# A change to a kernel

A Trainium2 kernel in raw Bass. Each change is traced through the code before it is run; then its result is given, and at the end why.

## The inputs

From the reference program:

~~~python
kernel_name = 'mk_adaln_attn_ffn_d2_seqx_r8_b4e510'
~~~

The reference program's inputs, by name, type and shape:

~~~text
x: float32 [4, 256, 256]
fside_BxSxS_0: float32 [4, 256, 256]
cond_512: float32 [4, 64]
L0_cond_w: float32 [256]
L0_cond_u: float32 [256]
L0_attn_Wq: float32 [256, 256]
L0_attn_bq: float32 [256]
L0_attn_Wk: float32 [256, 256]
L0_attn_bk: float32 [256]
L0_attn_Wv: float32 [256, 256]
L0_attn_bv: float32 [256]
L0_attn_Wo: float32 [256, 256]
L0_attn_bo: float32 [256]
L0_cond2_w: float32 [256]
L0_cond2_u: float32 [256]
L0_ffn_weight: bfloat16 [256, 256]
L1_cond_w: float32 [256]
L1_cond_u: float32 [256]
L1_attn_w_project: float32 [768, 256]
L1_attn_w_out: float32 [256, 256]
L1_cond2_w: float32 [256]
L1_cond2_u: float32 [256]
L1_ffn_wg_router: float32 [32, 256]
L1_ffn_w_gate: float32 [32, 256, 176]
L1_ffn_w_up: float32 [32, 256, 176]
L1_ffn_w_down: float32 [32, 176, 256]
L1_ffn_ws_gate: float32 [256, 352]
L1_ffn_ws_up: float32 [256, 352]
L1_ffn_ws_down: float32 [352, 256]
~~~

## The kernel

This version passes the check below. Parts that the changes do not touch are left out, as marked.

~~~python
from contextlib import ExitStack
import concourse.bass as bass
from concourse import mybir
P = 128
F32 = mybir.dt.float32
F32R = mybir.dt.float32r
BF16 = mybir.dt.bfloat16
I32 = mybir.dt.int32
U32 = mybir.dt.uint32
ACT = mybir.ActivationFunctionType
ALU = mybir.AluOpType
AX = mybir.AxisListType
B, T, C, TD = 4, 256, 256, 64
TOK = B * T
NC = C // P
NT = TOK // P
# ... lines 17 to 26 left out
E, TOPK, F, FS = 32, 6, 176, 352
CAP = 2 * (TOK * TOPK // E)
CT = CAP // P
GT = T // P
GROUPS = NT // GT
ROWS = E * CAP
# ... lines 33 to 36 left out
RINGE = 4
LEFT = C
WEIGHTS = C + 1
RW = C + 1 + E
# ... lines 41 to 46 left out
def build(nc, A, out):
    ctx = ExitStack()
    with ctx:
# ... lines 50 to 54 left out
        def sem(name):
            if name not in sems:
                sems[name] = ctx.enter_context(nc.semaphore(name))
            return sems[name]
        x = sb("x", [P, NC, TOK])
        side = sb("side", [P, NC, TOK])
        c_all = sb("c_all", [P, NC, TOK])
        sig = sb("sig", [P, NC, TOK])
        ek = sb("ek", [P, 2, NC, TOK])
        ratio = sb("ratio", [P, CONDS, NC, TOK])
# ... lines 65 to 88 left out
        S = ps("S", [P, HPT, 512])
# ... lines 90 to 92 left out
        w8raw = sb("w8raw", [P, NC, C], BF16)
        w8 = sb("w8", [P, NC, C], BF16)
# ... lines 95 to 100 left out
        x8m = sb("x8m", [P, NC, TOK])
        x8 = sb("x8", [P, NC, TOK], BF16)
        y8 = sb("y8", [P, NC, TOK], BF16)
        w_router = sb("w_router", [P, NC, E])
        ws_gu = sb("ws_gu", [P, NC, 2, FS])
        ws_d = sb("ws_d", [P, FST, C])
        tri_b = sb("tri_b", [P, P], BF16)
        ones_b = sb("ones_b", [P, P], BF16)
        expert_of = sb("expert_of", [P, E])
        logit_max = sb("logit_max", [P, NT])
        logit = sb("logit", [P, NT, E])
        score = sb("score", [P, NT, E])
        score_sum = sb("score_sum", [P, 2, NT])
        top_w = sb("top_w", [P, NT, 8])
        top_e = sb("top_e", [P, NT, 8], U32)
        top_ef = sb("top_ef", [P, NT, 8])
        w_sum = sb("w_sum", [P, 2, NT])
        mask_b = sb("mask_b", [P, NT, E], BF16)
        place = sb("place", [P, NT, TOPK])
        valid = sb("valid", [P, NT, TOPK])
        slot = sb("slot", [P, 3, NT, TOPK])
        slot_i = sb("slot_i", [P, NT, TOPK], U32)
        left = sb("left", [P, NT])
        mask = sb("mask", [P, NT, E])
        y_weight = sb("y_weight", [P, RINGE, CT])
        y_token = sb("y_token", [P, RINGE, CT], U32)
        sg = sb("sg", [P, 2, 512])
        early = ExitStack()
        def sb_early(name, shape, dt=F32):
            return early.enter_context(nc.sbuf_tensor(name, shape, dt))
        prob = sb_early("prob", [P, RING, 2, 3 * P])
        eu = sb_early("eu", [P, 2, 2, NC, T])
        fwd = sb_early("fwd", [P, 2, NC, T])
        fwd_s = sb_early("fwd_s", [P, 2, NC, T])
        both = sb_early("both", [P, 2, NC, T])
        nd = sb_early("nd", [P, 2, NC, T])
        rden = sb_early("rden", [P, 2, NC, T])
        wq = [sb_early(f"wq{l}", [P, NC, C]) for l in range(2)]
        wk = [sb_early(f"wk{l}", [P, NC, C]) for l in range(2)]
        wv = [sb_early(f"wv{l}", [P, NC, C]) for l in range(2)]
        wo = [sb_early(f"wo{l}", [P, NC, C]) for l in range(2)]
        early.close()
        wgu_s = sb("wgu_s", [P, 2, 2, NC, GU])
        xgT = sb("xgT", [P, 2, 2, NC, CAP])
        hidden_f = sb("hidden_f", [P, 2, 2, CAP])
        x_tok = sb("x_tok", [P, NT, RW])
        def over(t, lo, *shape):
            names = "abcd"[:len(t.shape) - 1]
            flat = t[tuple([slice(None)] * len(t.shape))].rearrange(f"p {' '.join(names)} -> p ({' '.join(names)})")
            n = 1
            for d in shape:
                n *= d
            names = "abcd"[:len(shape)]
            return flat[:, lo:lo + n].rearrange(f"p ({' '.join(names)}) -> p {' '.join(names)}",
                                                **dict(zip(names, shape)))
        w8f = over(c_all, 0, NC, C)
        w8m = over(c_all, NC * C, NC, C)
        chosen = over(prob, 0, NT, TOPK, E)
        base = over(side, 0, NT, C)
        hs = over(probT, 0, FST, 512)
        xg = over(ratio, 0, RINGE, CT, RW)
        wgu = over(ratio, RINGE * CT * RW, RINGE, NC, GU)
        wd = over(x8m, 0, RINGE, 2, C)
# ... lines 164 to 169 stand in the diff
        def ratios_of(L, b, last):
            n = 1 + 2 * b + L * (2 * B)
            if L == 0:
                return ((1, b, n, 1), (2, 0, n + 1, 0)) if last else ((0, b + 1, n, 1), (1, b, n + 1, 0))
            return ((3, b, n, 1),) if last else ((2, b + 1, n, 1), (3, b, n + 1, 0))
        AT = (dict(key=0, den=1, forward=2, backward=2, refine=3, done=3, bonus=1, num=2, inverse=2),
              dict(key=4, den=5, forward=6, backward=6, refine=7, done=7, bonus=5, num=6, inverse=6))
        RESIDUAL_AT = 2
        SCORING, PLACING = 13, 6
        def settle(eng, who):
            eng.sem_inc(sem(f"settled_{who}"), 1)
        def fast(ap):
            return ap.bitcast(F32R)
        def tok(b):
            return bass.ds(b * T, T)
        @block.sync
        def _(eng):
            eng.dma_start(vec[:, :], A["vec"]).then_inc(sem("vec_in"), 16)
            eng.dma_start(cond[:, :, :], A["cond"].rearrange("(o b) t -> o b t", o=1).broadcast_to([P, B, TD])).then_inc(sem("cond_in"), 16)
            eng.dma_start(x[:, :, :], A["x"]).then_inc(sem("x_in"), 16)
            eng.dma_start(side[:, :, 0:T], A["side"][:, :, 0:T]).then_inc(sem("side_in"), 16)
            eng.dma_start(side[:, :, T:], A["side"][:, :, T:]).then_inc(sem("side_rest_in"), 16)
            eng.dma_start(w8raw[:, :, :], A["w8"]).then_inc(sem("w8_in"), 16)
            eng.dma_start(ident[:, :], A["ident"]).then_inc(sem("const_in"), 16)
            eng.dma_start(ident_b[:, :], A["ident_b"]).then_inc(sem("const_in"), 16)
            eng.dma_start(causal_b[:, :], A["causal"]).then_inc(sem("const_in"), 16)
            for l in range(2):
                for n, w in (("wq", wq), ("wk", wk), ("wv", wv), ("wo", wo)):
                    eng.dma_start(w[l][:, :, :], A[f"{n}{l}"]).then_inc(sem(f"w{l}_in"), 16)
            for n, t in (("w_router", w_router), ("ws_gu", ws_gu), ("ws_d", ws_d), ("tri", tri_b), ("ones", ones_b),
                         ("expert_of", expert_of), ("left", left)):
                eng.dma_start(t[tuple([slice(None)] * len(t.shape))], A[n]).then_inc(sem("moe_in"), 16)
            eng.wait_ge(sem("zeros_made"), 1)
            n = 4
            flat = xe_rows.rearrange("(n p r) c -> n p r c", n=n, p=P)
# ... lines 205 to 210 stand in the diff
                eng.dma_start(wgu[:, j, :, :], A["wgu"][bass.ds(e, 1)].rearrange("e p k n -> (e p) k n"))\
                   .then_inc(sem(f"wgu_in{j}"), 16)
                if not first:
                    eng.wait_ge(sem("down_mm"), e - RINGE + 1)
                eng.dma_start(wd[:, j, :, :], A["wd"][bass.ds(e, 1)].rearrange("e p k n -> (e p) k n"))\
                   .then_inc(sem(f"wd_in{j}"), 16)
            def load_rows(e, j, first):
                if not first:
                    eng.wait_ge(sem("y_to"), 2 * (e - RINGE + 1))
                    eng.wait_ge(sem("x_turned"), NC * (e - RINGE + 1))
                eng.dma_start(xg[:, j, :, :], xe_rows[bass.ds(e * CAP, CAP), :].rearrange("(t p) c -> p t c", p=P))\
                   .then_inc(sem(f"xg_in{j}"), 16)
            eng.wait_ge(sem("c3_made"), B)
            for j in range(RINGE):
                load_weights(j, j, True)
            eng.wait_ge(sem("scattered"), 16 * NT * TOPK)
            for j in range(RINGE):
                load_rows(j, j, True)
            for t in range(NT):
                eng.wait_ge(sem("base_made"), t + 1)
                eng.dma_start(out[t * P:(t + 1) * P, :], base[:, t, :]).then_inc(sem("base_stored"), 16)
            with eng.Fori(0, E // RINGE - 1, 1) as g:
# ... lines 233 to 239 stand in the diff
            eng.memset(x8m[:, 0, :], 0.0).then_inc(sem("zeros_made"), 1)
            def bonus(b, n, buf):
                eng.wait_ge(sem("bonus_exp"), n + 1)
                settle(eng, "pool")
                eng.tensor_tensor(eu[:, buf, 1, :, :], eu[:, buf, 0, :, :], side[:, :, tok(b)], ALU.mult)\
                   .then_inc(sem("bonus_made"), 1)
            def numerator(n, buf):
                eng.wait_ge(sem("bonus_made"), n + 1)
                if not (isinstance(n, int) and n == 0):
                    eng.wait_ge(sem("ratio_made"), n)
                eng.wait_ge(sem("backward"), 2 * n + 2)
                settle(eng, "pool")
                eng.tensor_tensor(nd[:, 1, :, :], both[:, 1, :, :], eu[:, buf, 1, :, :], ALU.add)\
                   .then_inc(sem("num_made"), 1)
            def normalise(L, v, j):
                eng.wait_ge(sem(f"rtotal_{L}"), v + 1)
                settle(eng, "pool")
                for h in range(2):
                    for st, cols in HALVES:
                        p = prob[:, j % RING, h, cols]
                        ins = eng.tensor_scalar(p, p, rtotal[:, j % RING, st, h:h + 1], 1.0, ALU.mult, ALU.mult)
                ins.then_inc(sem(f"normal_{L}"), 1)
            eng.wait_ge(sem("side_in"), 16)
            bonus(0, 0, 0)
            numerator(0, 0)
            eng.wait_ge(sem("amax_w"), 1)
            eng.partition_all_reduce(gmax[:, 1:2], amax_w[:, :], P, bass.bass_isa.ReduceOp.max)\
               .then_inc(sem("gmax_w"), 1)
            def attention(L):
                for v in range(LAG - 1):
                    normalise(L, v, v)
                def batch(b, last):
                    for j in range(PAIRS):
                        if j < PAIRS - LAG + 1 or not last:
                            normalise(L, b * PAIRS + j + LAG - 1, j + LAG - 1)
                        for r, (i, bb, n, buf) in enumerate(ratios_of(L, b, last)):
                            if j == AT[r]["bonus"]:
                                bonus(bb, n, buf)
                            if j == AT[r]["num"]:
                                numerator(n, buf)
                with eng.Fori(0, B - 1, 1) as b:
                    batch(b, False)
                batch(B - 1, True)
            attention(0)
            eng.wait_ge(sem("amax_x"), B)
            eng.partition_all_reduce(amax_x[:, 1, :], amax_x[:, 0, :], P, bass.bass_isa.ReduceOp.max)\
               .then_inc(sem("gmax_x"), 1)
            for b in range(B):
                eng.wait_ge(sem("y8_made"), b + 1)
                eng.tensor_tensor(x[:, :, tok(b)], x[:, :, tok(b)], y8[:, :, tok(b)], ALU.add).then_inc(sem("x_res_8"), 1)
            attention(1)
            eng.wait_ge(sem("slots_zeroed"), 64)
            for t in range(NT):
                eng.wait_ge(sem("weights_made"), t // GT + 1)
                eng.wait_ge(sem("slots_made"), t // GT + 1)
                eng.wait_ge(sem("x_tok_made"), t + 1)
                for k in range(TOPK):
# ... lines 297 to 318 stand in the diff
            eng.activation(tf[:, :], tf[:, :], ACT.Sigmoid).then_inc(sem("tf_made"), 1)
            eng.wait_ge(sem("x_in"), 16)
            eng.activation(sig[:, :, :], x[:, :, :], ACT.Sigmoid).then_inc(sem("sig_made"), 1)
            eng.preload_act_table_set("natural_log_exp_and_others")
            eng.wait_ge(sem("vec_in"), 16)
            eng.activation(ew[:, :], vec[:, V_W:V_W + CONDS * NC], ACT.Exp).then_inc(sem("ew_made"), 1)
            eng.wait_ge(sem("ew_made"), 1)
            eng.activation(dw[:, :], ew[:, :], ACT.Exp, scale=-1.0).then_inc(sem("dw_made"), 1)
            eng.wait_ge(sem("k_capped"), 1)
            eng.activation(ek[:, 0, :, 0:T], ek[:, 1, :, 0:T], ACT.Exp).then_inc(sem("k_exp"), 1)
            def bonus_exp(n, buf):
                eng.wait_ge(sem("bonus_arg"), n + 1)
                eng.activation(eu[:, buf, 0, :, :], eu[:, buf, 1, :, :], ACT.Exp).then_inc(sem("bonus_exp"), 1)
            def inverse(n):
                eng.wait_ge(sem("den_capped"), n + 1)
                eng.activation(rden[:, 1, :, :], rden[:, 0, :, :], ACT.Ln).then_inc(sem("den_ln"), 1)
                eng.wait_ge(sem("den_ln"), n + 1)
                eng.activation(rden[:, 1, :, :], rden[:, 1, :, :], ACT.Exp, scale=-1.0).then_inc(sem("den_inv"), 1)
            bonus_exp(0, 0)
            eng.wait_ge(sem("k_capped"), 2)
            eng.activation(ek[:, 0, :, T:], ek[:, 1, :, T:], ACT.Exp).then_inc(sem("k_exp"), 1)
            inverse(0)
            def exps(L, v, j, first):
                eng.wait_ge(sem(f"max_{L}"), v + 1)
                if not (first and j < RING):
                    eng.wait_ge(sem(f"turned_{L}"), v - RING + 1)
                for h in range(2):
                    for st, cols in HALVES:
                        ins = eng.activation(prob[:, j % RING, h, cols], S[:, 2 * (j % 2) + h, cols], ACT.Exp,
                                             bias=negmax[:, j % RING, st, h:h + 1],
                                             accum_out=total[:, j % RING, st, h:h + 1])
                ins.then_inc(sem(f"exp_{L}"), 1)
            def turned_out(L, v, j):
                eng.wait_ge(sem(f"turned_{L}"), v + 1)
                eng.activation(probT[:, j % 2, :, :], TB[:, :, 0:3 * P], ACT.Copy).then_inc(sem(f"turned_out_{L}"), 1)
            def o_out(L, b, c, first):
                eng.wait_ge(sem(f"pv_{L}"), b * PAIRS + 4 * c + 4)
                if c == 0 and not first:
                    eng.wait_ge(sem(f"y_mm_{L}"), b)
                bias = vec[:, V_BV + c:V_BV + c + 1] if L == 0 else 0.0
                eng.activation(o_sb[:, c, :], OB[:, 0:T], ACT.Identity, bias=bias)\
# ... lines 360 to 411 left out
            sigmoid_x(0, B - 1)
            eng.wait_ge(sem("inv8"), 2)
            for b in range(B):
                eng.activation(c_all[:, :, tok(b)], c_all[:, :, tok(b)], ACT.Copy, scale=inv8[:, 0:1])\
                   .then_inc(sem("x8_scaled"), 1)
            eng.wait_ge(sem("scale_ab"), 1)
            for b in range(B + 1):
                if b < B:
                    eng.wait_ge(sem("lin8_mm"), b + 1)
                    eng.activation(y8[:, :, tok(b)], S[:, b, :].rearrange("p (c t) -> p c t", c=NC), ACT.Copy,
                                   scale=scale_ab[:, 0:1]).then_inc(sem("y8_made"), 1)
                if b:
                    sigmoid_x(8, b - 1)
            eng.preload_act_table_set("natural_log_exp_and_others")
            attention(1)
            sigmoid_x(1, B - 1)
            for q in range(GROUPS):
                tiles = slice(q * GT, (q + 1) * GT)
                eng.wait_ge(sem("logit_made"), q + 1)
                eng.activation(score[:, tiles, :], logit[:, tiles, :], ACT.Exp).then_inc(sem("score_exp"), 1)
                for t in range(q * GT, (q + 1) * GT):
                    eng.wait_ge(sem("x_tok_mm"), t + 1)
                    eng.activation(x_tok[:, t, 0:C], TB[:, t % 2, 0:C], ACT.Copy).then_inc(sem("x_tok_made"), 1)
            for n in range(TOK // 512 * FST):
                rows = slice(0, min(P, FS - n % FST * P))
                eng.wait_ge(sem("shared_mm"), n + 1)
                if n >= 2:
                    eng.wait_ge(sem("shared_h"), n - 1)
                eng.activation(sg[rows, n % 2, :], S[rows, n % 2 * 2, :], ACT.Silu).then_inc(sem("shared_silu"), 1)
                if n % FST == FST - 1:
                    for t in range(n // FST * 4, n // FST * 4 + 4):
                        eng.wait_ge(sem("base_mm"), t + 1)
                        eng.activation(base[:, t, :], TB[:, t % 2, 0:C], ACT.Copy).then_inc(sem("base_made"), 1)
            def silu(e, j, first):
                eng.wait_ge(sem("gu_mm"), e + 1)
                if not (first and j < 2):
                    eng.wait_ge(sem("h_made"), 2 * (e - 1))
                eng.activation(sil[:, j % 2, :], S[:, 0, 0:CAP], ACT.Silu).then_inc(sem("silu_made"), 1)
                eng.activation(sg[FH:, j % 2, 0:CAP], S[0:FH, 2, 0:CAP], ACT.Silu).then_inc(sem("silu_made"), 1)
            def rows_high(e, j):
# ... lines 452 to 462 stand in the diff
                ins.then_inc(sem("y_out"), 1)
            rows_high(0, 0)
            def group(g, first, last):
                for j in range(RINGE):
                    e = g * RINGE + j
                    if not (last and j == RINGE - 1):
# ... lines 469 to 480 stand in the diff
                for c in range(NC):
                    for k in range(NC):
                        ins = eng.matmul(dst[:, c * T:(c + 1) * T], w[:, k, c * P:(c + 1) * P], cst[:, k, :],
                                         start=k == 0, stop=k == NC - 1)
                ins.then_inc(sem(n_out), 1)
            def q_mm(L, b, first):
                if first:
                    eng.wait_ge(sem(f"w{L}_in"), 64)
                if not first:
                    eng.wait_ge(sem("ratio_made"), 2 * b + 2 * B * L)
                elif L:
                    eng.wait_ge(sem("c_ready_1"), 1)
                else:
                    eng.wait_ge(sem("ratio_made"), 1)
                if not first:
                    eng.wait_ge(sem(f"v_out_{L}"), b)
                    if not (isinstance(b, int) and b == 1):
                        eng.wait_ge(sem(f"x_res_{L}"), b - 1)
                project(PJ, wq[L], f"q_mm_{L}")
            def k_mm(L, b):
                eng.wait_ge(sem(f"q_out_{L}"), b + 1)
                project(PJ, wk[L], f"k_mm_{L}")
            def v_mm(L, b, t):
                if t == 0:
                    eng.wait_ge(sem(f"k_out_{L}"), b + 1)
                for k in range(NC):
                    ins = eng.matmul(PJ[:, t * C:(t + 1) * C], cst[:, k, t * P:(t + 1) * P], wv[L][:, k, :],
                                     start=k == 0, stop=k == NC - 1)
                if t == SPL - 1:
                    ins.then_inc(sem(f"v_mm_{L}"), 1)
            def y_mm(L, b, c, last):
                if c == 0:
                    eng.wait_ge(sem(f"o_out_{L}"), NC * (b + 1))
                    if last:
                        eng.wait_ge(sem(f"x_res_{L}"), b)
                    else:
                        eng.wait_ge(sem(f"v_out_{L}"), b + 2)
                for k in range(NC):
                    ins = eng.matmul(PJ[:, c * T:(c + 1) * T], wo[L][:, k, c * P:(c + 1) * P], o_sb[:, k, :],
                                     start=k == 0, stop=k == NC - 1)
# ... lines 521 to 609 left out
            def logits(q):
# ... lines 611 to 615 left out
                for t in range(q * GT, (q + 1) * GT):
                    for k in range(NC):
                        ins = eng.matmul(PJ[:, t * E:(t + 1) * E], c_all[:, k, t * P:(t + 1) * P], w_router[:, k, :],
# ... lines 619 to 626 left out
            def places(q):
# ... lines 628 to 630 left out
                t, cols = q * GT, slice(q * GT * E, (q + 1) * GT * E)
                eng.matmul(OB[:, cols], tri_b[:, :], mask_b[:, t:t + GT, :].rearrange("p t e -> p (t e)"),
                           start=True, stop=False)
                for before in range(t):
                    eng.matmul(OB[:, cols], ones_b[:, :], mask_b[:, before:before + 1, :].broadcast_to([P, GT, E]),
                               start=False, stop=False)
                for n in range(1, GT):
                    ins = eng.matmul(OB[:, (t + n) * E:(t + GT) * E], ones_b[:, :],
                                     mask_b[:, t + n - 1:t + n, :].broadcast_to([P, GT - n, E]), start=False,
# ... lines 640 to 651 left out
            def shared_out(h):
                for t in range(4 * h, 4 * h + 4):
                    if t >= 2:
                        eng.wait_ge(sem("base_made"), t - 1)
                    else:
                        eng.wait_ge(sem("x_tok_made"), NT)
# ... lines 658 to 661 left out
                    for f in range(FST):
                        rows = min(P, FS - f * P)
                        ins = eng.matmul(TB[:, t % 2, 0:C], hs[0:rows, f, (t - 4 * h) * P:(t - 4 * h + 1) * P],
# ... lines 665 to 678 left out
            def turn_rows(e, j, g, first):
                eng.wait_ge(sem(f"xg_in{j % RINGE}"), 16 * (g + 1))
                for k in range(NC):
                    if first:
                        eng.wait_ge(sem("base_made"), NT)
                    else:
                        eng.wait_ge(sem("x_lo"), NC * (e - 1) + k + 1)
                    for t in range(CT):
# ... lines 687 to 704 left out
            def down(e, j, g, first):
                eng.wait_ge(sem(f"wd_in{j}"), 16 * (g + 1))
                eng.wait_ge(sem("h_made"), 2 * e + 2)
                if not first:
                    eng.wait_ge(sem("y_out"), e)
                for t in range(CT):
                    dst = PJ[:, t * C:(t + 1) * C] if t < 2 else OB[:, 0:C]
# ... lines 712 to 725 left out
            with eng.Fori(1, E // RINGE - 1, 1) as g:
                group(g, False, False)
            group(E // RINGE - 1, False, True)
            down(E - 1, RINGE - 1, E // RINGE - 1, False)
        @block.vector
        def _(eng):
            eng.wait_ge(sem("cond_in"), 16)
            eng.tensor_reduce(tf[:, :], cond[:, :, :], AX.X, ALU.add).then_inc(sem("tf_sum"), 1)
# ... lines 734 to 737 left out
            eng.tensor_scalar(half_tf[:, :], tf[:, :], 0.5, 0.5, ALU.mult, ALU.add).then_inc(sem("tf_parts"), 1)
            eng.tensor_scalar(neg_out_tf[:, :], tf[:, :], -0.2, -0.8, ALU.mult, ALU.add).then_inc(sem("tf_parts"), 1)
            eng.wait_ge(sem("dw_made"), 1)
            eng.wait_ge(sem("tf_parts"), 2)
            eng.tensor_tensor(decay[:, :, :], dw[:, :].rearrange("p (n o) -> p n o", o=1).broadcast_to([P, CONDS * NC, B]),
                              half_tf[:, :].rearrange("p (o b) -> p o b", o=1).broadcast_to([P, CONDS * NC, B]), ALU.mult)\
               .then_inc(sem("decay_made"), 1)
            eng.wait_ge(sem("decay_made"), 1)
            eng.tensor_scalar(decay_p[:, :, :], decay[:, :, :], 1.0, None, ALU.add).then_inc(sem("decay_parts"), 1)
            eng.tensor_scalar(decay_m[:, :, :], decay[:, :, :], -1.0, 1.0, ALU.mult, ALU.add).then_inc(sem("decay_parts"), 1)
            eng.wait_ge(sem("decay_parts"), 2)
            eng.tensor_tensor(decay_q[:, :, :], decay_p[:, :, :], decay_m[:, :, :], ALU.mult).then_inc(sem("decay_q"), 1)
            def bonus_arg(i, b, n, buf):
                if not (isinstance(n, int) and n < 2):
                    eng.wait_ge(sem("num_made"), n - 1)
                for c in range(NC):
                    ins = eng.tensor_scalar(eu[:, buf, 1, c, :], side[:, c, tok(b)],
                                            vec[:, V_U + i * NC + c:V_U + i * NC + c + 1], 30.0, ALU.add, ALU.min)
                ins.then_inc(sem("bonus_arg"), 1)
            def scan_forward(i, b, n, kv):
                for c in range(NC):
                    d = decay[:, i * NC + c, bass.ds(b, 1)].broadcast_to([P, T])
                    ins = eng.tensor_tensor_scan(fwd[:, kv, c, :], d, ek[:, kv, c, tok(b)], 0.0, ALU.mult, ALU.add)
                ins.then_inc(sem("forward"), 1)
                eng.wait_ge(sem("forward"), 2 * n + kv + 1)
                for c in range(NC):
                    eng.tensor_scalar(last[:, kv, c:c + 1], fwd[:, kv, c, T - 1:T], decay[:, i * NC + c, bass.ds(b, 1)],
                                      None, ALU.mult)
                for c in range(NC):
                    ins = eng.tensor_scalar(fwd_s[:, kv, c, :], fwd[:, kv, c, :], decay_q[:, i * NC + c, bass.ds(b, 1)],
                                            None, ALU.mult)
                ins.then_inc(sem("scaled"), 1)
            def scan_backward(i, b, n, kv):
                eng.wait_ge(sem("scaled"), 2 * n + kv + 1)
                if kv and not (isinstance(n, int) and n == 0):
                    eng.wait_ge(sem("num_made"), n)
                for c in range(NC):
                    d = decay[:, i * NC + c, bass.ds(b, 1)].broadcast_to([P, T])
                    ins = eng.tensor_tensor_scan(both[:, kv, c, ::-1], d, fwd_s[:, kv, c, ::-1],
                                                 last[:, kv, c:c + 1], ALU.mult, ALU.add)
                ins.then_inc(sem("backward"), 1)
            def denominator(n, buf):
                eng.wait_ge(sem("backward"), 2 * n + 1)
                eng.wait_ge(sem("bonus_exp"), n + 1)
                eng.tensor_tensor(nd[:, 0, :, :], both[:, 0, :, :], eu[:, buf, 0, :, :], ALU.add)\
# ... lines 783 to 796 left out
            def gate(b, n, sigmoid, nsig):
                eng.wait_ge(sem(sigmoid), nsig)
                eng.wait_ge(sem("newton"), 2 * n + 2)
                eng.scalar_tensor_tensor(rden[:, 1, :, :], sig[:, :, tok(b)], neg_out_tf[:, bass.ds(b, 1)],
                                         rden[:, 0, :, :], ALU.mult, ALU.mult).then_inc(sem("gated"), 1)
            def next_input(L, b, n, ngate):
                eng.wait_ge(sem("gated"), ngate)
                eng.wait_ge(sem("num_made"), n + 1)
                if not (isinstance(b, int) and b == 0):
# ... lines 806 to 808 left out
            def apply(dst, i, b, done, sigmoid, nsig, nratio):
                eng.wait_ge(sem(sigmoid), nsig)
                eng.wait_ge(sem("ratio_made"), nratio)
                eng.scalar_tensor_tensor(dst, sig[:, :, tok(b)], neg_out_tf[:, bass.ds(b, 1)],
# ... lines 813 to 840 left out
            def q_out(L, b, first):
# ... lines 842 to 844 left out
                for c in range(NC):
                    for par in range(2):
                        bias = vec[:, V_BQ + c:V_BQ + c + 1] if L == 0 else 0.0
                        ins = eng.tensor_scalar(q_sb[:, 2 * c + par, :], PJ[:, c * T:(c + 1) * T], bias,
                                                vec[:, V_MASK + par:V_MASK + par + 1], ALU.add, ALU.mult)
# ... lines 850 to 859 left out
            def residual(L, b):
                eng.wait_ge(sem(f"y_mm_{L}"), b + 1)
                for c in range(NC):
                    bias = vec[:, V_BO + c:V_BO + c + 1] if L == 0 else 0.0
                    ins = eng.scalar_tensor_tensor(x[:, c, tok(b)], PJ[:, c * T:(c + 1) * T], bias,
                                                   x[:, c, tok(b)], ALU.add, ALU.add)
                ins.then_inc(sem(f"x_res_{L}"), 1)
            def quantise(dst, v, m, name, count):
# ... lines 868 to 872 left out
                eng.tensor_tensor(v, v, m, ALU.add).then_inc(sem(name), 1)
# ... lines 874 to 896 left out
                    for j in range(PAIRS):
                        v = b * PAIRS + j
                        if j < PAIRS - LAG or not last:
                            maxima(L, v + LAG, j + LAG)
                        if j < PAIRS - LAG + 1 or not last:
                            totals(L, v + LAG - 1, j + LAG - 1)
                        if j == RESIDUAL_AT and not first:
                            residual(L, b - 1)
                        for r, (i, bb, n, buf) in enumerate(ratios_of(L, b, last)):
                            if j == AT[r]["key"]:
                                bonus_arg(i, bb, n, buf)
                                scan_forward(i, bb, n, 0)
                            if j == AT[r]["den"]:
                                scan_backward(i, bb, n, 0)
                                denominator(n, buf)
                            if j == AT[r]["forward"]:
                                scan_forward(i, bb, n, 1)
                            if j == AT[r]["backward"]:
                                scan_backward(i, bb, n, 1)
                            if j == AT[r]["refine"]:
                                refine(n)
                                if i == 2 * L and not last:
                                    gate(bb, n, *(("sig_made", 1), ("sig_8", bb + 1))[L])
                            if j == AT[r]["done"]:
                                if i == 2 * L and not last:
                                    next_input(L, bb, n, bb + 1 if L == 0 else B + bb)
                                else:
                                    make_ratio(i, bb, n)
                        if j == PAIRS - LAG - 1 and not last:
                            q_out(L, b + 1, False)
                    if last:
                        for done in range(B - 1):
                            condition(L, done)
                        residual(L, b)
                        condition(L, b)
                batch(0, True, False)
                with eng.Fori(1, B - 1, 1) as b:
                    batch(b, False, False)
                batch(B - 1, False, True)
            attention(0)
            eng.wait_ge(sem("gmax_x"), 1)
            eng.tensor_reduce(gmax[:, 0:1], amax_x[:, 1, :], AX.X, ALU.max).then_inc(sem("gmax_all"), 1)
            scale_of(0, "gmax_all")
            eng.tensor_tensor(scale_ab[:, :], scale8[:, 0:1], scale8[:, 1:2], ALU.mult).then_inc(sem("scale_ab"), 1)
            eng.wait_ge(sem("slots_zeroed"), 64)
            for b in range(B):
                eng.wait_ge(sem("x8_scaled"), b + 1)
                quantise(x8[:, :, tok(b)], c_all[:, :, tok(b)], x8m[:, :, tok(b)], "x8q", 3 * b)
            eng.wait_ge(sem("v_mm_0"), B)
            apply(cst[:, :, :], 2, 0, "c_ready_1", "sig_8", 1, 2 * B + 1)
            attention(1)
            lg = PJ[:, 0:NT * E].rearrange("p (t e) -> p t e", t=NT)
            def along(v, n):
                return v.rearrange("p (t o) -> p t o", o=1).broadcast_to([P, GT, n])
            def choose(q):
                tiles, at = range(q * GT, (q + 1) * GT), SCORING * q
                g = slice(q * GT, (q + 1) * GT)
                eng.wait_ge(sem("logit_mm"), q + 1)
                eng.tensor_reduce(logit_max[:, g], lg[:, g, :], AX.X, ALU.max).then_inc(sem("scoring"), 1)
                eng.wait_ge(sem("scoring"), at + 1)
                eng.tensor_tensor(logit[:, g, :], lg[:, g, :], along(logit_max[:, g], E), ALU.subtract)\
                   .then_inc(sem("logit_made"), 1)
                eng.wait_ge(sem("score_exp"), q + 1)
                eng.tensor_reduce(score_sum[:, 0, g], score[:, g, :], AX.X, ALU.add).then_inc(sem("scoring"), 1)
                eng.wait_ge(sem("scoring"), at + 2)
                eng.reciprocal(score_sum[:, 1, g], score_sum[:, 0, g]).then_inc(sem("scoring"), 1)
                eng.wait_ge(sem("scoring"), at + 3)
                eng.tensor_tensor(score[:, g, :], score[:, g, :], along(score_sum[:, 1, g], E), ALU.mult)\
                   .then_inc(sem("scoring"), 1)
                eng.wait_ge(sem("scoring"), at + 4)
                for t in tiles:
                    ins = eng.max(top_w[:, t, :], score[:, t, :])
                ins.then_inc(sem("scoring"), 1)
                eng.wait_ge(sem("scoring"), at + 5)
                for t in tiles:
                    ins = eng.max_index(top_e[:, t, :], top_w[:, t, :], score[:, t, :])
                ins.then_inc(sem("scoring"), 1)
                eng.wait_ge(sem("scoring"), at + 6)
                eng.tensor_copy(top_ef[:, g, :], top_e[:, g, :]).then_inc(sem("scoring"), 1)
                eng.wait_ge(sem("scoring"), at + 7)
                for t in tiles:
                    ins = eng.tensor_tensor(chosen[:, t, :, :],
                                            expert_of[:, :].rearrange("p (o e) -> p o e", o=1).broadcast_to([P, TOPK, E]),
                                            top_ef[:, t, 0:TOPK].rearrange("p (k o) -> p k o", o=1)
                                            .broadcast_to([P, TOPK, E]), ALU.is_equal)
                ins.then_inc(sem("scoring"), 1)
                eng.wait_ge(sem("scoring"), at + 8)
                eng.tensor_reduce(mask[:, g, :], chosen[:, g, :, :].rearrange("p t k e -> p t e k"), AX.X, ALU.add)\
# ... lines 985 to 987 left out
                eng.tensor_reduce(w_sum[:, 0, g], top_w[:, g, 0:TOPK], AX.X, ALU.add).then_inc(sem("scoring"), 1)
                eng.wait_ge(sem("scoring"), at + 10)
                eng.tensor_scalar(w_sum[:, 1, g], w_sum[:, 0, g], 1e-20, None, ALU.add).then_inc(sem("scoring"), 1)
# ... lines 991 to 993 left out
                eng.tensor_tensor(mask[:, g, :], mask[:, g, :], along(w_sum[:, 0, g], E), ALU.mult)\
# ... lines 995 to 997 left out
                eng.tensor_tensor(x_tok[:, g, WEIGHTS:WEIGHTS + E], mask[:, g, :], score[:, g, :], ALU.mult)\
                   .then_inc(sem("weights_made"), 1)
            def place_group(q):
                g, at = slice(q * GT, (q + 1) * GT), PLACING * q
                eng.wait_ge(sem("place_mm"), q + 1)
                for t in range(q * GT, (q + 1) * GT):
                    ins = eng.tensor_tensor(chosen[:, t, :, :], chosen[:, t, :, :],
                                            OB[:, t * E:(t + 1) * E].rearrange("p (o e) -> p o e", o=1)
                                            .broadcast_to([P, TOPK, E]), ALU.mult)
                ins.then_inc(sem("placing"), 1)
                eng.wait_ge(sem("placing"), at + 1)
                eng.tensor_reduce(place[:, g, :], chosen[:, g, :, :], AX.X, ALU.add).then_inc(sem("placing"), 1)
                eng.wait_ge(sem("placing"), at + 2)
                eng.tensor_scalar(valid[:, g, :], place[:, g, :], float(CAP), None, ALU.is_lt).then_inc(sem("placing"), 1)
                eng.wait_ge(sem("placing"), at + 3)
                eng.tensor_tensor(slot[:, 0, g, :], place[:, g, :], valid[:, g, :], ALU.mult).then_inc(sem("placing"), 1)
                eng.tensor_scalar(slot[:, 2, g, :], valid[:, g, :], -float(ROWS), float(ROWS), ALU.mult, ALU.add)\
                   .then_inc(sem("placing"), 1)
                eng.wait_ge(sem("placing"), at + 5)
                eng.scalar_tensor_tensor(slot[:, 1, g, :], top_ef[:, g, 0:TOPK], float(CAP), slot[:, 0, g, :],
                                         ALU.mult, ALU.add).then_inc(sem("placing"), 1)
                eng.wait_ge(sem("placing"), at + PLACING)
                eng.tensor_tensor(slot_i[:, g, :], slot[:, 1, g, :], slot[:, 2, g, :], ALU.add)\
                   .then_inc(sem("slots_made"), 1)
            choose(0)
            for q in range(1, GROUPS):
                choose(q)
                place_group(q - 1)
            place_group(GROUPS - 1)
            for n in range(TOK // 512 * FST):
                rows = slice(0, min(P, FS - n % FST * P))
                eng.wait_ge(sem("shared_silu"), n + 1)
                if n >= FST:
                    eng.wait_ge(sem("base_mm"), 4)
                eng.tensor_tensor(hs[rows, n % FST, :], sg[rows, n % 2, :], S[rows, n % 2 * 2 + 1, :], ALU.mult)\
                   .then_inc(sem("shared_h"), 1)
            def weights_split(e, j, g):
                eng.wait_ge(sem(f"wgu_in{j}"), 16 * (g + 1))
                if not (isinstance(e, int) and e < 2):
                    eng.wait_ge(sem("gu_mm"), e - 1)
                eng.tensor_copy(fast(wgu_s[:, j % 2, HI, :, :]), wgu[:, j, :, :]).then_inc(sem("w_hi"), 1)
                eng.wait_ge(sem("w_hi"), e + 1)
                eng.tensor_tensor(fast(wgu_s[:, j % 2, LO, :, :]), wgu[:, j, :, :], wgu_s[:, j % 2, HI, :, :],
                                  ALU.subtract).then_inc(sem("wgu_low"), 1)
# ... lines 1042 to 1048 stand in the diff
                   .then_inc(sem("y_to"), 1)
            def rows_low(e, j):
                for k in range(NC):
                    eng.wait_ge(sem("x_hi"), NC * e + k + 1)
                    eng.tensor_tensor(fast(xgT[:, j % 2, LO, k, :]), TB[:, k, 0:CAP], xgT[:, j % 2, HI, k, :], ALU.subtract)\
                       .then_inc(sem("x_lo"), 1)
            def hidden(e, j):
                if not (isinstance(e, int) and e < 2):
                    eng.wait_ge(sem("down_mm"), e - 1)
                eng.wait_ge(sem("silu_made"), 2 * e + 1)
                eng.tensor_tensor(hidden_f[:, j % 2, 0, :], sil[:, j % 2, :], S[:, 1, 0:CAP], ALU.mult)\
                   .then_inc(sem("h_made"), 1)
                eng.wait_ge(sem("silu_made"), 2 * e + 2)
                eng.tensor_tensor(hidden_f[FH:, j % 2, 1, :], sg[FH:, j % 2, 0:CAP], S[FH:, 2, 0:CAP],
                                  ALU.mult).then_inc(sem("h_made"), 1)
            for j in range(2):
                eng.memset(hidden_f[0:FH, j, 1, :], 0.0).then_inc(sem("h_padded"), 1)
            eng.wait_ge(sem("h_padded"), 2)
            weights_split(0, 0, 0)
            weights_split(1, 1, 0)
            send_to(0, 0, 0)
            rows_low(0, 0)
            def group(g, first, last):
                for j in range(RINGE):
                    e = g * RINGE + j
                    final = last and j == RINGE - 1
                    if not final:
                        rows_low(e + 1, j + 1)
                    hidden(e, j)
                    if not (last and j >= RINGE - 2):
                        weights_split(e + 2, (j + 2) % RINGE, g + (j + 2) // RINGE)
                    if not final:
                        send_to(e + 1, (j + 1) % RINGE, g + (j + 1) // RINGE)
            group(0, True, False)
            with eng.Fori(1, E // RINGE - 1, 1) as g:
                group(g, False, False)
            group(E // RINGE - 1, False, True)
def layout(inputs):
    import numpy as np
    def chunks(w, n=NC):
        return np.ascontiguousarray(w.reshape(n, P, -1).transpose(1, 0, 2))
    f32 = {k: np.asarray(v) for k, v in inputs.items()}
    bf16 = f32["L0_ffn_weight"].dtype
    a = {"x": chunks(f32["x"].reshape(TOK, C).T), "side": chunks(f32["fside_BxSxS_0"].reshape(TOK, C).T),
# ... lines 1093 to 1106 left out
    for l, (q, k, v, o) in enumerate(((f32["L0_attn_Wq"], f32["L0_attn_Wk"], f32["L0_attn_Wv"], f32["L0_attn_Wo"]),
                                      (proj[:C], proj[C:2 * C], proj[2 * C:], f32["L1_attn_w_out"]))):
# ... lines 1109 to 1112 left out
    a["ws_gu"] = chunks(np.stack([f32["L1_ffn_ws_gate"], f32["L1_ffn_ws_up"]], 1).reshape(C, 2 * FS)).reshape(P, NC, 2, FS)
    wsd = np.zeros((FST * P, C), np.float32)
    wsd[:FS] = f32["L1_ffn_ws_down"]
    a["ws_d"] = chunks(wsd, FST)
    wgu = np.zeros((E, C, GU), np.float32)
# ... lines 1118 to 1120 left out
    a["wgu"] = np.ascontiguousarray(wgu.reshape(E, NC, P, GU).transpose(0, 2, 1, 3))
    wd = np.zeros((E, P, 2, C), np.float32)
# ... lines 1123 to 1127 left out
    a["left"] = (TOK - np.arange(NT)[None, :] * P - np.arange(P)[:, None]).astype(np.float32)
    a["expert_of"] = np.tile(np.arange(E, dtype=np.float32), (P, 1))
    return a
def kernel(**inputs):
# ... lines 1132 to 1136 left out
    args = {n[3:]: nc.dram_tensor(n, v.shape, mybir.dt.from_np(v.dtype), kind="ExternalInput").ap()
            for n, v in arrays.items()}
    out = nc.dram_tensor("out_0", (TOK, C), F32, kind="ExternalOutput").ap()
    build(nc, args, out)
    r = run_bass_kernel_spmd(nc, [arrays], core_ids=[0])
    return np.asarray(r.results[0]["out_0"]).reshape(B, T, C)
~~~

## The check

Each version is built for the chip and then run in the instruction-level simulator with its race detector on. The run must end, and the outputs must be finite and agree with the reference within bounds. A version can fail by a data race, a semaphore race, a deadlock, NaN or inf, wrong values, a read of memory that it has not written, or a refusal by the build. The simulator fills memory that was never written with NaN and refuses most reads of bytes that still belong to an earlier tile. The race detector takes semaphore waits and drains, with what follows from them, as order. Queue order serves between TensorE's matmuls and transposes, except in the row-tile case below; on another engine it does not order a compute instruction's write after an earlier compute instruction's read, whatever the distance. It also counts as data races, when nothing orders them, two engines on one PSUM bank and 32-partition quadrant, reads included; two matmuls from different row tiles of one tiling mode into one bank and quadrant; and two Pool instructions in which different Q7 cores both read or both write the same 16 partitions, the cores being counted from each operand's start partition. A wait on an engine's compute instruction covers its earlier compute instructions. Most reads of SBUF or PSUM bytes last written under another tensor's name are refused, padding included.

## Change 1, to the kernel above

~~~diff
--- before.py
+++ after.py
@@ -164,6 +164,7 @@
         sil = over(ek, 3072, 2, CAP)
         ye_sb = over(sig, 0, 2, CT, C)
         xe_rows = nc.dram_tensor("xe_rows", [ROWS, RW], F32).ap()
+        odd_out = nc.dram_tensor("odd_out", [TOK, C], F32).ap()
         block = ctx.enter_context(nc.Block())
         SPL = T // P
         HALVES = ((0, slice(0, P)), (1, slice(P, 3 * P)))
@@ -205,6 +206,8 @@
             for i in range(n):
                 eng.dma_start(flat[i], x8m[:, 0:1, 0:RW].broadcast_to([P, ROWS // (n * P), RW]))\
                    .then_inc(sem("slots_zeroed"), 16)
+            eng.dma_start(odd_out.rearrange("(p r) c -> p r c", p=P), x8m[:, 0:1, 0:C].broadcast_to([P, NT, C]))\
+               .then_inc(sem("odd_zeroed"), 16)
             def load_weights(e, j, first):
                 if not first:
                     eng.wait_ge(sem("wgu_low"), e - RINGE + 1)
@@ -233,7 +236,8 @@
                 for j in range(RINGE):
                     load_rows((g + 1) * RINGE + j, j, False)
                     load_weights((g + 1) * RINGE + j, j, False)
-            eng.wait_ge(sem("added"), 16 * CT * E)
+            eng.wait_ge(sem("added_0"), 16 * CT * (E // 2))
+            eng.wait_ge(sem("merged"), 16)
         @block.gpsimd
         def _(eng):
             eng.memset(v_sb[:, :, :, :], 0.0).then_inc(sem("v_zeroed"), 1)
@@ -297,22 +301,27 @@
                     eng.indirect_dma_start(xe_rows, bass.IndirectOffsetOnAxis(slot_i[:, t, k:k + 1], 0),
                                            x_tok[:, t, :], None, bounds_check=ROWS - 1, oob_is_err=False)\
                        .then_inc(sem("scattered"), 16)
-            def add(e, j):
+            def add(e, j, g):
                 eng.wait_ge(sem("y_out"), e + 1)
-                if not (isinstance(e, int) and e == 0):
-                    eng.wait_ge(sem("added"), 16 * CT * e)
+                if not (isinstance(e, int) and e < 2):
+                    eng.wait_ge(sem(f"added_{j % 2}"), 16 * CT * (g * (RINGE // 2) + j // 2))
                 settle(eng, "pool")
                 for t in range(CT):
-                    eng.indirect_dma_start(out, bass.IndirectOffsetOnAxis(y_token[:, j, t:t + 1], 0),
+                    eng.indirect_dma_start((out, odd_out)[j % 2], bass.IndirectOffsetOnAxis(y_token[:, j, t:t + 1], 0),
                                            ye_sb[:, j % 2, t, :], None, bounds_check=TOK - 1, oob_is_err=False,
-                                           compute_op=ALU.add).then_inc(sem("added"), 16)
+                                           compute_op=ALU.add).then_inc(sem(f"added_{j % 2}"), 16)
             eng.wait_ge(sem("base_stored"), 16 * NT)
+            eng.wait_ge(sem("odd_zeroed"), 16)
             def group(g):
                 for j in range(RINGE):
-                    add(g * RINGE + j, j)
+                    add(g * RINGE + j, j, g)
             group(0)
             with eng.Fori(1, E // RINGE, 1) as g:
                 group(g)
+            for j in range(2):
+                eng.wait_ge(sem(f"added_{j}"), 16 * CT * (E // 2))
+            eng.dma_start(out.rearrange("(p r) c -> p (r c)", p=P), odd_out.rearrange("(p r) c -> p (r c)", p=P),
+                          max_dma_last_dim=4096, accum_op=ALU.add).then_inc(sem("merged"), 16)
         @block.scalar
         def _(eng):
             eng.wait_ge(sem("tf_sum"), 1)
@@ -452,11 +461,11 @@
                 for k in range(NC):
                     eng.wait_ge(sem("x_turned"), NC * e + k + 1)
                     eng.activation(fast(xgT[:, j % 2, HI, k, :]), TB[:, k, 0:CAP], ACT.Copy).then_inc(sem("x_hi"), 1)
-            def y_out(e, j):
+            def y_out(e, j, g):
                 eng.wait_ge(sem("down_mm"), e + 1)
                 eng.wait_ge(sem("y_to"), 2 * e + 2)
                 if not (isinstance(e, int) and e < 2):
-                    eng.wait_ge(sem("added"), 16 * CT * (e - 1))
+                    eng.wait_ge(sem(f"added_{j % 2}"), 16 * CT * (g * (RINGE // 2) + j // 2))
                 for t in range(CT):
                     src = PJ[:, t * C:(t + 1) * C] if t < 2 else OB[:, 0:C]
                     ins = eng.activation(ye_sb[:, j % 2, t, :], src, ACT.Copy, scale=y_weight[:, j, t:t + 1])
@@ -469,12 +478,12 @@
                         rows_high(e + 1, j + 1)
                     silu(e, j, first)
                     if not (first and j == 0):
-                        y_out(e - 1, (j - 1) % RINGE)
+                        y_out(e - 1, (j - 1) % RINGE, g if j else g - 1)
             group(0, True, False)
             with eng.Fori(1, E // RINGE - 1, 1) as g:
                 group(g, False, False)
             group(E // RINGE - 1, False, True)
-            y_out(E - 1, RINGE - 1)
+            y_out(E - 1, RINGE - 1, E // RINGE - 1)
         @block.tensor
         def _(eng):
             def project(dst, w, n_out):
@@ -1042,7 +1051,7 @@
             def send_to(e, j, g):
                 eng.wait_ge(sem(f"xg_in{j}"), 16 * (g + 1))
                 if not (isinstance(e, int) and e < RINGE):
-                    eng.wait_ge(sem("added"), 16 * CT * (e - RINGE + 1))
+                    eng.wait_ge(sem(f"added_{j % 2}"), 16 * CT * ((g - 1) * (RINGE // 2) + j // 2 + 1))
                 eng.tensor_scalar(y_token[:, j, :], xg[:, j, :, LEFT], -1.0, float(TOK), ALU.mult, ALU.add)\
                    .then_inc(sem("y_to"), 1)
                 eng.tensor_copy(y_weight[:, j, :].rearrange("p (t o) -> p t o", o=1), xg[:, j, :, bass.ds(e + WEIGHTS, 1)])\
~~~

### Trace

**Step 1. Hunks in order.**
- H1: declares DRAM tensor `odd_out` [1024, 256] F32.
- H2 (sync): a new DMA writes all of `odd_out` from `x8m[:, 0:1, 0:C]`, broadcast to [128, 8, 256], incrementing `odd_zeroed` by 16.
- H3 (sync tail): the wait on `added` becomes waits on `added_0` and `merged`.
- H4 (Pool): `add` takes `g`, targets `out` or `odd_out` by `j % 2`, and uses `added_{j%2}`. A wait on `odd_zeroed` is added. After the loop, an accumulating DMA goes from `odd_out` to `out`.
- H5, H6 (ScalarE): `y_out` takes `g`; its ring wait on `ye_sb` uses the parity semaphore.
- H7 (VectorE): `send_to` waits on the parity semaphore before it overwrites `y_token` and `y_weight`.

Constants: CAP = 2*(6144//32) = 384, CT = 3, RINGE = 4, E = 32, NT = 8, RW = 289.

**Step 2. Shapes of the zeroing DMA.** `odd_out.rearrange("(p r) c -> p r c", p=P)` is [128, 8, 256]. The source [128, 1, 256] broadcasts to [128, 8, 256]. Elements match, only the source repeats, and the destination names each element once. `x8m[:, 0, :]` is zeroed by Pool's `memset(...).then_inc(sem("zeros_made"), 1)`, and sync executes `eng.wait_ge(sem("zeros_made"), 1)` before this DMA. The bytes are written and ordered before the read, so that side is closed.

**Step 3. Who overwrites `x8m` after this read?** The buffer is used again twice.
- VectorE: `quantise(x8[:, :, tok(b)], c_all[:, :, tok(b)], x8m[:, :, tok(b)], "x8q", 3 * b)`, where `x8m` is argument `m`. The visible body line reads `m`; the lines that would write it are left out.
- Sync: `wd = over(x8m, 0, RINGE, 2, C)`, written by `eng.dma_start(wd[:, j, :, :], ...)` in `load_weights(j, j, True)`. This one is fully printed.

For j = 0, `wd[:, 0]` covers flat elements 0 to 511 of each `x8m` partition. The new DMA reads flat elements 0 to 255. They overlap on every partition.

**Step 4. Does any wait order the `wd` write after the new read?** The old zeroing DMAs into `xe_rows` also read `x8m`. They are protected by VectorE's `eng.wait_ge(sem("slots_zeroed"), 64)` just before the quantise loop; VectorE's later work then leads to `eng.wait_ge(sem("c3_made"), B)` on sync before the first `load_weights`. The threshold 64 is 4 DMAs times 16, exactly the four `flat[i]` transfers. The new DMA is issued after those four and increments a different semaphore, so 64 can be reached while it is still reading.

Its own semaphore is waited on in one place: Pool's `eng.wait_ge(sem("odd_zeroed"), 16)`. That stands after attention(1), after the scatters, and after `eng.wait_ge(sem("base_stored"), 16 * NT)`. `base_stored` is raised by sync DMAs issued after `load_weights(j, j, True)` for all four j. Pool's wait therefore comes well after the `wd` write is issued and orders nothing before it.

**Step 5. Could another path close it?** A wait covering a later sync instruction would help. The next sync DMA after the zeroing one in program order is the `wgu` load for j = 0, followed at once by the `wd` load; between the two, with `first` true, there is no wait. Sync's only intervening wait is `c3_made`, raised by other engines, none of which has waited on `odd_zeroed`.

Could sharing the SP queue serve as order? The Trainium skill's DMA page says data descriptors carry no barrier, nothing orders DMAs across the 16 engines, and the completion semaphore is the order an author has. This is a write-after-read pair with no order. If the hidden lines of `quantise` write `m`, VectorE's write is a second, earlier pair of the same kind, since it has waited only for `slots_zeroed`.

**Step 6. Parity counts in `add`.** Each `add` gives 3 * 16 = 48 to its parity.
- e = 2 (g 0, j 2): waits `added_0` >= 48 * 1; only e = 0 precedes it. Exact.
- e = 5 (g 1, j 1): 48 * 2; e = 1 and 3 precede. Exact.
- e = 31 (g 7, j 3): 48 * 15; fifteen odd experts precede.

All earlier increments of a parity have landed before the next `add` of that parity issues its own, so a threshold cannot be met by a mixture. Accumulates into one tensor never overlap. Even and odd go to different DRAM tensors.

**Step 7. `y_out` ring.** `ye_sb[:, j % 2]` was last read by e - 2. For e = 3, called from group g = 1, j = 0 as `y_out(3, 3, 0)`: threshold 48 * (0 + 1), covering e = 1. For e = 31: g = 7, 48 * 15. Both match.

**Step 8. `send_to` ring.** Slot j was last used by e - 4. For e = 4 (g 1, j 0) the threshold is 48 * (0 + 0 + 1), so e = 0 is done. For e = 7 (g 1, j 3) it is 48 * 2, so e = 1 and 3 are done. For e = 31 it is 48 * (12 + 1 + 1) = 672, fourteen odd experts through e = 27. No circular wait arises, since each needs only earlier experts.

**Step 9. Tail.** Pool waits 48 * 16 = 768 on both parities, then issues the accumulating DMA, which the skill permits on GpSimd only, and Pool is the issuer. DRAM to DRAM shapes are both [128, 2048]. The skill does not say how `max_dma_last_dim` acts. Sync waits for `merged`, so the end is covered.

**Step 10. Forecast.** The parity arithmetic, rings and final merge hold. The added read of `x8m` is left out of the guard `slots_zeroed` >= 64, and the reuse of `x8m` (by `wd`, and probably by the quantiser) has no order after it. The detector judges by order rather than by timing, so a data race on `x8m` is the expected first failure; the small remaining doubt is over how same-queue DMAs are treated and the hidden quantiser lines.

Verdict before the run: it fails with a data race (chance of passing: 6 in 100).

### Result

The version failed with a data race.

~~~text
RaceCondition: Single-core race (core 0)
WRITE(x8m) without proper synchronization with prior op READ(x8m) that updates odd_zeroed to 16, but this WRITE only waited on odd_zeroed >= 0. The prior op is SDMA packets on HWDGE queue of SP (qSPDynamicHW) engines 0,1,2,3,4,5,6,7,8,9,10,11,12,13,14,15 (#28 on engine 0).
Prior Instruction I-81 :  SP DMACopy out=[dt.float32@odd_out_set:[[256, 1024], [1, 1], [1, 256]]] in=[dt.float32@x8m_set:[[2048, 128], [0, 8], [1, 256]]] queue=qSPDynamicHW mode=Copy oob_is_err=True cce_op=AluOpType.bypass single_packet=False ant_dge_precooked=False  update:S[odd_zeroed]+=16
Current Instruction I-4483 : DVE TensorScalarPtr wait:S[x8_scaled]>=1 out=[dt.int32@x8m_set:[[2048, 128], [1024, 2], [1, 256]]] in=[dt.int32@c_all_set:[[2048, 128], [1024, 2], [1, 256]], 2139095040] op0=AluOpType.bitwise_and reverse0=False op1=AluOpType.bypass reverse1=False apply_transpose=False is_tensor_scalar_addr=False is_scalar_tensor_tensor=False is_tensor_tensor_scan=False negate_second_output=False  update:S[x8q]++1
~~~

## Trying a fix

Steps 4 and 5 found it: I-81 reads `x8m` and raises `odd_zeroed`, while VectorE's I-4483, the `quantise` write, waited on `odd_zeroed` >= 0. VectorE must wait for 16 beside `slots_zeroed`; its chain to `c3_made` then likely covers the `wd` loads too.

~~~diff
--- before.py
+++ after.py
@@ -949,4 +949,5 @@
             eng.tensor_tensor(scale_ab[:, :], scale8[:, 0:1], scale8[:, 1:2], ALU.mult).then_inc(sem("scale_ab"), 1)
             eng.wait_ge(sem("slots_zeroed"), 64)
+            eng.wait_ge(sem("odd_zeroed"), 16)
             for b in range(B):
                 eng.wait_ge(sem("x8_scaled"), b + 1)
~~~

The full count of the zeroing DMA now precedes every `quantise` write to `x8m`, and the `wd` loads should inherit that order as they do for `slots_zeroed`. No deadlock arises, because sync issues the DMA after waiting only for `zeros_made`. The parity counts hold for both rings. The remaining risk is a fault hidden so far in the final accumulating DMA or in a left-out line; it seems small. Chance of passing: 87 in 100.

The patched version passed the check.

The pass confirms that VectorE's added wait for `odd_zeroed` orders the read of `x8m` before the `quantise` write; the patched version was not run on a chip. It cures the fault and gives up only the freedom of `quantise` to start before that DMA has landed. That `wd` is covered through `c3_made` rests on left-out lines, as the try's "likely" says. Counting the DMA in `slots_zeroed` and raising its thresholds would be another place.

## Why change 1 failed

The deciding rule comes from the Trainium skill's DMA page: a DMA's data is known to have moved only once its full completion count has arrived. Before the change every zeroing read of `x8m` was one of the four `flat[i]` transfers, so VectorE's wait for 64 protected the buffer.

On a chip a late read could therefore put nonzero bytes into `odd_out`, which the merge adds to `out`. Attention(0) runs in between, so such timing is not likely; not run.

The trace in hindsight. Steps 3 to 5 decided it: the `x8m` read escapes the `slots_zeroed` guard. The trace put `wd` first; the run stopped at the DVE write of `quantise`, which the trace gave as a possibility because the lines writing `m` are left out. That doubt is settled. The `wd` pair is not in the message, and its `c3_made` link rests on left-out lines; the patched version passed with no wait added on sync.

Step 5 is false where VectorE "has waited only for `slots_zeroed`": the loop also runs `eng.wait_ge(sem("x8_scaled"), b + 1)`, though that does not order the added read.

Step 5 also goes too far in calling the `wd` pair one "with no order". Within one ring, that is one queue of one DMA engine, a later packet's write comes after an earlier packet's read; across engines nothing is ordered. Both DMAs are on the SP queue, so the pair lacks order only where their packets for the same bytes fall on different engines, which the printed text does not show.

Step 6 is false in "Accumulates into one tensor never overlap": the CT = 3 indirect DMAs of one `add` have no wait between them.

The counts recompute: 15, 14, 672, 768.

To carry over. When a DMA that reads a reused buffer is added beside guarded ones, check that every later writer is ordered after its read. Here a wait that counts it gives that order, through the same semaphore with the threshold raised by 16 or through a semaphore of its own; the writer may make that wait itself or follow an instruction that is ordered after it.
